# A change to a kernel

A Trainium2 kernel in raw Bass. Each change is traced through the code before it is run; then its result is given, and at the end why.

## The inputs

From the reference program:

~~~python
kernel_name = 'mk_adj_resnorm_d2_adj_256_8a5bd3'
~~~

The reference program's inputs, by name, type and shape:

~~~text
x: float32 [8, 2048, 256]
adj: int32 [2048, 2048]
L0_gnn_Wq: float32 [256, 256]
L0_gnn_bq: float32 [256]
L0_gnn_Wk: float32 [256, 256]
L0_gnn_bk: float32 [256]
L0_gnn_Wv: float32 [256, 256]
L0_gnn_bv: float32 [256]
L0_gnn_Wo: float32 [256, 256]
L0_gnn_bo: float32 [256]
L0_gnn_gamma: float32 [256]
L0_gnn_beta: float32 [256]
L1_gnn_W: float32 [256, 256]
L1_gnn_a: float32 [512, 1]
~~~

## The kernel

This version passes the check below. Parts that the changes do not touch are left out, as marked.

~~~python
from contextlib import ExitStack
import concourse.bass as bass
from concourse import mybir
ALU = mybir.AluOpType
ACT = mybir.ActivationFunctionType
F32 = mybir.dt.float32
BF16 = mybir.dt.bfloat16
I32 = mybir.dt.int32
I8 = mybir.dt.int8
P = 128
HEADS = 4
CLIP = 10.0
EPS = 1e-5
ALPHA = 0.2
BIG = 1.0e38
CW = 512
RING = 8
SEG = 256
def layer0(nc, x, xT, adjT, wqT, wkT, wvT, woT, bq, bk, bv, bo, gamma, beta, x1):
    B, N, F = x.shape
    KB = F // P
    DH = F // HEADS
    PAIRS = HEADS // 2
    JB = N // P
    NC = N // CW
    T = CW // P
    STEPS = NC * JB
    HALF = P // 2
    QUAD = P // HEADS
    HALVES = DH // QUAD
    LIM = CLIP * DH ** 0.5
    SJ = SEG // P
    SEGS = STEPS // SJ
    CSEGS = JB // SJ
    LAG = 2
    AHEAD = RING // SJ
    TO = T // 2
    VU = JB // 2
    assert SJ == 2 and NC == 4 and JB == 16 and B >= 2 and HALVES == 2 and T == 4
    uses = {0: ("k", 3, 0), 1: ("v", 2), 2: ("k", 3, 1), 4: ("v", 3), 5: ("q", 1, 0), 10: ("v", 4), 11: ("q", 1, 1),
            12: ("v", 5), 14: ("v", 6), 16: ("v", 7), 26: ("q", 2, 0), 28: ("q", 2, 1), 32: ("q", 3, 0),
            34: ("q", 3, 1)}
    LAST_Q = 34
    uses.update({JB * c + 6 + 2 * t: ("o", t) for c in range(NC) for t in range(TO)})
    NEXT = {48: ("q", 0, 0), 50: ("q", 0, 1), 52: ("k", 0, 0), 53: ("k", 0, 1), 57: ("k", 1, 0), 58: ("k", 1, 1),
            59: ("v", 0), 60: ("k", 2, 0), 61: ("v", 1), 62: ("k", 2, 1)}
    assert not set(uses) & set(NEXT)
    order = sorted([*uses, *NEXT])
    PRJ = len(order)
    FIRST = len(NEXT)
    LAST = B * PRJ
    def count(b, per, n=0):
        i, s = b
        return i * per + (s * per + n)
    def batch_of(d, b):
        return d[b[0] + b[1]] if b[1] else d[b[0]]
    def following(b):
        return b[0], b[1] + 1
    def back(b, n, per):
        return (b, n) if n >= 0 else ((b[0], b[1] - 1), n + per)
    def use_number(b, n, more):
        skipped = 0 if more else sum(other < n for other in NEXT)
        return count(b, PRJ, FIRST + order.index(n) - skipped)
    def use_at(b, n, more):
        if n in uses:
            return b, uses[n]
        return (following(b), NEXT[n]) if more and n in NEXT else None
    def run(engine, prologue, chunk, tail):
        prologue()
        for c in range(2):
            chunk((0, 0), c, c, True)
        with engine.Fori(0, B - 1) as i:
            for s, c in ((0, 2), (0, 3), (1, 0), (1, 1)):
# ... lines 74 to 77 left out
    with ExitStack() as ctx:
        def sb(name, shape, dt=F32):
            return ctx.enter_context(nc.sbuf_tensor(name, shape, dt))
        def sem(name):
            return ctx.enter_context(nc.semaphore(name))
# ... lines 83 to 116 left out
        sc_ps = ctx.enter_context(nc.psum_tensor("sc_ps", [P, PAIRS, 2, CW], F32))
        ctx_ps = ctx.enter_context(nc.psum_tensor("ctx_ps", [P, HALVES, CW], F32))
        den_ps = ctx.enter_context(nc.psum_tensor("den_ps", [P, CW], F32))
        prj_ps = ctx.enter_context(nc.psum_tensor("prj_ps", [P, CW], F32))
# ... lines 121 to 130 left out
        s_k = sem("k_ready")
        s_v = sem("v_ready")
        s_prj = sem("prj_filled")
        s_prjfree = sem("prj_read")
        s_q = sem("q_ready")
        s_exp = sem("probs_ready")
        s_pv = sem("context_added")
        s_part = sem("first_rows_added")
        s_waited = sem("waits_over")
        s_pool = sem("segment_summed")
        s_den = sem("den_ready")
        s_ln = sem("den_logged")
        s_inv = sem("den_inverted")
        s_norm = sem("segment_normed")
        s_acc = sem("segment_added")
        s_xb = sem("x_plus_bo")
        s_xbeta = sem("x_plus_beta")
        s_bn = [sem("stats_1"), sem("stats_2")]
        s_ag = [sem("mean_var_1"), sem("mean_var_2")]
# ... lines 150 to 153 left out
        s_gam = sem("times_gamma")
        s_z = sem("plus_x")
        s_x1 = [sem("x1_stored0"), sem("x1_stored1")]
        def head_rows(hh):
            return slice(HALF * hh, HALF * hh + HALF)
        def quad(h):
            return slice(QUAD * h, QUAD * h + QUAD)
# ... lines 161 to 164 left out
        def _(sp):
            for w, d in ((wk, wkT), (wv, wvT), (wq, wqT), (wo, woT)):
                sp.dma_start(w[:, :, :], d.rearrange("(k p) o -> p k o", p=P)).then_inc(s_w, 16)
            sp.dma_start(x_cols[:, :, :], xT[0].rearrange("(k p) n -> p k n", p=P)).then_inc(s_xT, 16)
            for i in range(NC * 4):
                if i >= 4:
                    sp.wait_ge(s_flag, 2 * (i - 3))
                sp.dma_start(stage[:, i % 4, :].rearrange("p (a i) -> p a i", a=4),
                             adj_v[i // 4, i % 4]).then_inc(s_adj[i % 4], 16)
            def load_rows(b, c):
                sp.wait_ge(s_xfree, count(b, NC, c + 1))
                sp.dma_start(x_rows[:, c % 2, :, :], batch_of(x, b)[c * CW:(c + 1) * CW, :]
                             .rearrange("(t p) f -> p t f", p=P)).then_inc(s_x[c % 2], 16)
            def store_x1(b, c):
                sp.wait_ge(s_n[1], count(b, NC * T, (c + 1) * T))
                sp.dma_start(batch_of(x1, b)[c * CW:(c + 1) * CW, :].rearrange("(t p) f -> p t f", p=P),
                             res[:, c % 2, :, :]).then_inc(s_x1[c % 2], 16)
            def chunk(b, c, prev, more):
                if prev == 2:
                    store_x1(*back(b, c - 2, NC))
                load_rows(b, c)
                if c == 2 and more:
                    sp.wait_ge(s_prj, use_number(b, LAST_Q, more) + 1)
                    sp.dma_start(x_cols[:, :, :], batch_of(xT, following(b))
                                 .rearrange("(k p) n -> p k n", p=P)).then_inc(s_xT, 16)
            def tail(b):
                store_x1(b, NC - 2)
                store_x1(b, NC - 1)
                for s in s_x1:
                    sp.wait_ge(s, 16 + 16 * B * NC // 2)
            run(sp, lambda: None, chunk, tail)
        @block.gpsimd
        def _(pool):
            pool.memset(ones[:, :], 1.0).then_inc(s_ones, 1)
            pool.memset(minus_half[:, :], -0.5).then_inc(s_ones, 1)
# ... lines 200 to 205 left out
            def inverse_deviation(b, c, which):
                pool.wait_ge(s_ag[which], count(b, NC * T, T * (c + 1)))
                pool.tensor_tensor(var_eps[:, which, :], mv[:, which, :, 1], eps_t[:, :], ALU.add)\
                    .then_inc(s_ve[which], 1)
                pool.wait_ge(s_ve[which], count(b, NC, c + 1))
                pool.tensor_tensor(rstd[:, which, :], var_eps[:, which, :], minus_half[:, :], ALU.pow)\
                    .then_inc(s_pw[which], 1)
                pool.tensor_tensor(less_mean[:, which, :], zeros[:, :], mv[:, which, :, 0], ALU.subtract)\
                    .then_inc(s_pw[which], 1)
                pool.wait_ge(s_pw[which], count(b, 2 * NC, 2 * (c + 1)))
                pool.tensor_tensor(nmr[:, which, :], less_mean[:, which, :], rstd[:, which, :], ALU.mult)\
                    .then_inc(s_rs[which], 1)
            def sum_segment(b, q, p):
                pair = slice(2 * p, 2 * p + 2)
                pool.wait_ge(s_den, count(b, SEGS, q + 1))
                pool.wait_ge(s_exp, count(b, PAIRS * STEPS, PAIRS * (SJ * q + 1) + p + 1))
                pool.tensor_tensor(psums[:, q % 2, pair, :], probs[:, (SJ * q) % RING, pair, :],
                                   probs[:, (SJ * q + 1) % RING, pair, :], ALU.add).then_inc(s_pool, 1)
# ... lines 224 to 232 left out
            def chunk(b, c, prev, more):
                for k in range(CSEGS):
                    q = c * CSEGS + k
                    if prev or k >= 1:
                        sum_segment(*back(b, q - 1, SEGS), 0)
                    if prev or k >= LAG + 1:
                        add_segment(*back(b, q - LAG - 1, SEGS))
                    if prev or k >= 1:
                        sum_segment(*back(b, q - 1, SEGS), 1)
                    if k == 5 and prev:
                        inverse_deviation(*back(b, c - 1, NC), 0)
                    if k == 2 and prev == 2:
                        inverse_deviation(*back(b, c - 2, NC), 1)
            def tail(b):
                sum_segment(b, SEGS - 1, 0)
                add_segment(b, SEGS - LAG - 1)
                sum_segment(b, SEGS - 1, 1)
                inverse_deviation(b, NC - 2, 1)
                for q in range(SEGS - LAG, SEGS):
                    add_segment(b, q)
                inverse_deviation(b, NC - 1, 0)
                inverse_deviation(b, NC - 1, 1)
            run(pool, lambda: None, chunk, tail)
        @block.scalar
        def _(act):
# ... lines 258 to 265 left out
            def take_k(b, c, p):
                act.activation(k_cols[:, p, c * CW:(c + 1) * CW], prj_ps[:, :], ACT.Identity,
                               bias=bk_c[:, p:p + 1]).then_inc(s_k, 1)
                act.wait_ge(s_k, count(b, PAIRS * NC, PAIRS * c + p + 1))
                act.sem_inc(s_prjfree, 1)
            def take_q(b, c, p):
                act.activation(q_cols[:, c % 2, p, :], prj_ps[:, :], ACT.Identity,
                               bias=bq_c[:, p:p + 1]).then_inc(s_q, 1)
                act.wait_ge(s_q, count(b, PAIRS * NC, PAIRS * c + p + 1))
                act.sem_inc(s_prjfree, 1)
            def take_v(b, g):
                act.activation(v_rows[:, 2 * g:2 * g + 2, :], prj_ps[:, :].rearrange("p (t f) -> p t f", f=F),
                               ACT.Copy).then_inc(s_v, 1)
                act.wait_ge(s_v, count(b, VU, g + 1))
                act.sem_inc(s_prjfree, 1)
            def take(of, use, number):
                kind, *which = use
                if kind in "kqv":
                    act.wait_ge(s_prj, number + 1)
                if kind == "v":
                    take_v(of, *which)
                if kind == "k":
                    take_k(of, *which)
                if kind == "q":
                    take_q(of, *which)
            def norm(b, c, t, which):
                if t == 0:
                    act.wait_ge(s_rs[which], count(b, NC, 1 + c + 1))
                    if which == 1:
                        act.wait_ge(s_z, count(b, 2 * NC, 2 * c + 2))
                act.activation(res[:, c % 2, t, :], res[:, c % 2, t, :], ACT.Identity,
                               scale=rstd[:, which, t:t + 1], bias=nmr[:, which, t:t + 1])\
                   .then_inc(s_n[which], 1)
            def invert(b, q):
                act.wait_ge(s_den, count(b, SEGS, 2 + q + 1))
                act.wait_ge(s_norm, count(b, SEGS, q + 1))
                act.activation(inv_den[:, q % 2, :], den_ps[:, :], ACT.Ln).then_inc(s_ln, 1)
                act.wait_ge(s_ln, count(b, SEGS, 1 + q + 1))
                act.activation(inv_den[:, q % 2, :], inv_den[:, q % 2, :], ACT.Exp, scale=-1.0)\
                   .then_inc(s_inv, 1)
            def prologue():
                for u, n in enumerate(NEXT):
                    take((0, 0), NEXT[n], u)
            def exponential(b, n, p):
                pair = slice(2 * p, 2 * p + 2)
                act.wait_ge(s_read, count(b, PAIRS * STEPS, 2 + PAIRS * n + p + 1))
                act.activation(probs[:, n % RING, pair, :], probs[:, n % RING, pair, :], ACT.Exp,
                               scale=DH ** -0.5).then_inc(s_exp, 1)
            def chunk(b, c, prev, more):
                for k in range(CSEGS):
                    n = c * JB + SJ * k
                    first = use_at(b, n, more)
                    second = use_at(b, n + 1, more)
                    exponential(b, n, 0)
                    if prev and k in (6, 7):
                        norm(*back(b, c - 1, NC), 1 + 2 * (k - 6), 0)
                    if prev == 2 and k in (3, 4):
                        norm(*back(b, c - 2, NC), 2 * (k - 3), 1)
                    exponential(b, n, 1)
                    if first:
                        take(*first, use_number(b, n, more))
                    if prev or k >= LAG:
                        invert(*back(b, n // SJ - LAG, SEGS))
                    exponential(b, n + 1, 0)
                    if prev and k in (5, 6):
                        norm(*back(b, c - 1, NC), 2 * (k - 5), 0)
                    if prev == 2 and k in (3, 4):
                        norm(*back(b, c - 2, NC), 2 * (k - 3) + 1, 1)
                    exponential(b, n + 1, 1)
                    if second:
                        take(*second, use_number(b, n + 1, more))
            def tail(b):
                for t in range(T):
                    norm(b, NC - 2, t, 1)
                for q in range(SEGS - LAG, SEGS):
                    invert(b, q)
                for which in range(2):
                    for t in range(T):
                        norm(b, NC - 1, t, which)
            run(act, prologue, chunk, tail)
        @block.tensor
        def _(pe):
# ... lines 348 to 351 left out
            pe.wait_ge(s_ones, 1)
            def project(b, use, number):
                kind, *which = use
                pe.wait_ge(s_prjfree, number + 1)
                if kind == "k":
                    c, p = which
                    for k in range(KB):
                        for g in range(P // QUAD):
                            at = p * P + g * QUAD
                            last = pe.matmul(prj_ps[quad(g), :], wk[:, k, at:at + QUAD],
                                             x_cols[:, k, c * CW:(c + 1) * CW], start=(k == 0), stop=(k == KB - 1))
                if kind == "q":
                    c, p = which
                    for k in range(KB):
                        for g in range(P // QUAD):
                            at = p * P + g * QUAD
                            last = pe.matmul(prj_ps[quad(g), :], wq[:, k, at:at + QUAD],
                                             x_cols[:, k, c * CW:(c + 1) * CW], start=(k == 0), stop=(k == KB - 1))
                if kind == "v":
                    two, = which
                    for t in range(2):
                        for k in range(KB):
                            for g in range(P // QUAD):
                                at = (2 * two + t) * P + g * QUAD
                                last = pe.matmul(prj_ps[quad(g), t * F:(t + 1) * F], x_cols[:, k, at:at + QUAD],
                                                 wv[:, k, :], start=(k == 0), stop=(k == KB - 1))
                if kind == "o":
                    (at, c), two = b, which[0]
                    if two == 0:
                        pe.wait_ge(s_acc, count(at, SEGS, 2 + CSEGS * (c + 1)))
                    for t in range(2):
                        for z in range(HALVES):
                            for g in range(P // QUAD):
                                i = (2 * two + t) * P + g * QUAD
                                last = pe.matmul(prj_ps[quad(g), t * F:(t + 1) * F], ctx_t[:, c % 2, z, i:i + QUAD],
                                                 wo[:, z, :], start=(z == 0), stop=(z == HALVES - 1))
                last.then_inc(s_prj, 1)
            def waited():
                pe.sem_inc(s_waited, 1)
            def scores(b, n, p):
                c, j = divmod(n, JB)
                if j == 0:
                    pe.wait_ge(s_q, count(b, PAIRS * NC, PAIRS * (c + 1)))
                if c == 0 and j % T == 0:
                    pe.wait_ge(s_k, count(b, PAIRS * NC, PAIRS * (j // T + 1)))
                pe.wait_ge(s_read, count(b, PAIRS * STEPS, PAIRS * n + p + 1))
                waited()
                for g in range(P // QUAD):
                    for hh in range(2):
                        rows = head_rows(hh)
                        at = j * P + g * QUAD
                        last = pe.matmul(sc_ps[quad(g), p, hh, :], k_cols[rows, p, at:at + QUAD],
                                         q_cols[rows, c % 2, p, :], start=True, stop=True)
                last.then_inc(s_fill, 1)
            def den_part(q, r, h):
                return pe.matmul(den_ps[quad(h), :], ones[head_rows(r), :], psums[head_rows(r), q % 2, h, :],
                                 start=(r == 0), stop=(r == 1))
            def ctx_part(q, r, z, odd, h, start=False, stop=False):
                n = SJ * q + odd
                at = h * DH + z * QUAD
                return pe.matmul(ctx_ps[quad(h), z, :], v_rows[head_rows(r), n % JB, at:at + QUAD],
                                 probs[head_rows(r), n % RING, h, :], start=start, stop=stop)
            def prj_part(of, use, r, k, g, t, start=False, stop=False):
                kind, *which = use
                rows = head_rows(r)
                if kind == "k":
                    c, p = which
                    at = p * P + g * QUAD
                    return pe.matmul(prj_ps[quad(g), t * F:(t + 1) * F], wk[rows, k, at:at + QUAD],
                                     x_cols[rows, k, c * CW + t * F:c * CW + (t + 1) * F], start=start, stop=stop)
                if kind == "q":
                    c, p = which
                    at = p * P + g * QUAD
                    return pe.matmul(prj_ps[quad(g), t * F:(t + 1) * F], wq[rows, k, at:at + QUAD],
                                     x_cols[rows, k, c * CW + t * F:c * CW + (t + 1) * F], start=start, stop=stop)
                two = which[0]
                at = (2 * two + t) * P + g * QUAD
                if kind == "v":
                    return pe.matmul(prj_ps[quad(g), t * F:(t + 1) * F], x_cols[rows, k, at:at + QUAD],
                                     wv[rows, k, :], start=start, stop=stop)
                return pe.matmul(prj_ps[quad(g), t * F:(t + 1) * F], ctx_t[rows, of[1] % 2, k, at:at + QUAD],
                                 wo[rows, k, :], start=start, stop=stop)
            def contexts_ready(b, q):
                c, k = divmod(q, CSEGS)
                if c == 0:
                    pe.wait_ge(s_v, count(b, VU, k + 1))
                pe.wait_ge(s_norm, count(b, SEGS, q + 2))
                pe.wait_ge(s_exp, count(b, PAIRS * STEPS, PAIRS * SJ * (q + 1)))
                waited()
            def sums_ready(b, q):
                pe.wait_ge(s_pool, count(b, PAIRS * SEGS, PAIRS * (q + 1)))
                pe.wait_ge(s_ln, count(b, SEGS, q + 1))
                waited()
            def other_rows_done(b, q, half):
                pe.wait_ge(s_part, count(b, 2 * SEGS, 2 * q + half + 1))
                waited()
            def pair_alone(b, n, at, q):
                scores(b, n, 0)
                sums_ready(at, q)
                contexts_ready(at, q)
                for h in range(HEADS):
                    den_part(q, 0, h)
                    ctx_part(q, 1, 1, 0, h, start=True)
                for h in range(HEADS):
                    ctx_part(q, 0, 0, 0, h, start=True)
                    last = ctx_part(q, 1, 1, 1, h)
                last.then_inc(s_part, 1)
                scores(b, n, 1)
                other_rows_done(at, q, 0)
                for h in range(HEADS):
                    den = den_part(q, 1, h)
                    last = ctx_part(q, 0, 0, 1, h)
                den.then_inc(s_den, 1)
                last.then_inc(s_part, 1)
                scores(b, n + 1, 0)
                other_rows_done(at, q, 1)
                for h in range(HEADS):
                    ctx_part(q, 0, 1, 0, h)
                    ctx_part(q, 1, 0, 0, h)
                for h in range(HEADS):
                    ctx_part(q, 0, 1, 1, h, stop=True)
                    last = ctx_part(q, 1, 0, 1, h, stop=True)
                last.then_inc(s_pv, 1)
                scores(b, n + 1, 1)
            def pair_with(b, n, at, q, of, use, number):
                scores(b, n, 0)
                sums_ready(at, q)
                pe.wait_ge(s_prjfree, number + 1)
                waited()
                if use == ("o", 0):
                    pe.wait_ge(s_acc, count(of[0], SEGS, 2 + CSEGS * (of[1] + 1)))
                    waited()
                for h in range(HEADS):
                    den_part(q, 0, h)
                    prj_part(of, use, 1, 0, h, 0, start=True)
                for h in range(HEADS):
                    prj_part(of, use, 1, 0, h, 1)
                contexts_ready(at, q)
                for h in range(HEADS):
                    ctx_part(q, 0, 0, 0, h, start=True)
                    prj_part(of, use, 1, 1, h, 0)
                for h in range(HEADS):
                    last = prj_part(of, use, 1, 1, h, 1)
                last.then_inc(s_part, 1)
                scores(b, n, 1)
                other_rows_done(at, q, 0)
                for h in range(HEADS):
                    prj_part(of, use, 0, 0, h, 0)
                    last = den_part(q, 1, h)
                for h in range(HEADS):
                    prj_part(of, use, 0, 0, h, 1)
                last.then_inc(s_den, 1)
                for h in range(HEADS):
                    prj_part(of, use, 0, 1, h, 0)
                    ctx_part(q, 1, 1, 0, h, start=True)
                for h in range(HEADS):
                    last = prj_part(of, use, 0, 1, h, 1, stop=True)
                last.then_inc(s_prj, 1)
                for h in range(HEADS):
                    ctx_part(q, 0, 0, 1, h)
                    last = ctx_part(q, 1, 1, 1, h)
                last.then_inc(s_part, 1)
                scores(b, n + 1, 0)
                other_rows_done(at, q, 1)
                for h in range(HEADS):
                    ctx_part(q, 0, 1, 0, h)
                    ctx_part(q, 1, 0, 0, h)
                for h in range(HEADS):
                    ctx_part(q, 0, 1, 1, h, stop=True)
                    last = ctx_part(q, 1, 0, 1, h, stop=True)
                last.then_inc(s_pv, 1)
                scores(b, n + 1, 1)
            def context(b, q):
                contexts_ready(b, q)
                for n in range(SJ * q, SJ * q + SJ):
                    for z in range(HALVES):
                        for h in range(HEADS):
                            at = h * DH + z * QUAD
                            last = pe.matmul(ctx_ps[quad(h), z, :], v_rows[:, n % JB, at:at + QUAD],
                                             probs[:, n % RING, h, :], start=(n % SJ == 0), stop=(n % SJ == SJ - 1))
                last.then_inc(s_pv, 1)
            def denominator(b, q):
                sums_ready(b, q)
                for h in range(HEADS):
                    last = pe.matmul(den_ps[quad(h), :], ones[:, :], psums[:, q % 2, h, :], start=True, stop=True)
                last.then_inc(s_den, 1)
            def prologue():
                pe.wait_ge(s_bo, HALVES)
# ... lines 540 to 547 left out
            def chunk(b, c, prev, more):
                for k in range(CSEGS):
                    n = c * JB + SJ * k
                    at, q = back(b, n // SJ - LAG, SEGS)
                    first = use_at(b, n, more)
                    second = use_at(b, n + 1, more)
                    if n == min(NEXT) and more:
                        pe.wait_ge(s_xT, count(b, 16, 32))
                    if first and first[1][0] == "o":
                        number = use_number(b, n, more)
                        if prev:
                            first = back(b, c - 1, NC), first[1]
                        else:
                            if first[1][1] == 0:
                                pe.wait_ge(s_prjfree, number + 1)
                                pe.sem_inc(s_prj, TO)
                            first = None
                    if not prev and k < LAG:
                        for i in (n, n + 1):
                            for p in range(PAIRS):
                                scores(b, i, p)
                            if i == n and first:
                                project(*first, use_number(b, n, more))
                    elif first:
                        pair_with(b, n, at, q, *first, use_number(b, n, more))
                    else:
                        pair_alone(b, n, at, q)
                    if second:
                        project(*second, use_number(b, n + 1, more))
            def tail(b):
                for q in range(SEGS - LAG, SEGS):
                    denominator(b, q)
                    context(b, q)
                for t in range(TO):
                    project((b, NC - 1), ("o", t), LAST + t)
            run(pe, prologue, chunk, tail)
        @block.vector
        def _(dve):
# ... lines 586 to 599 left out
            def normalise(b, q):
                c, k = divmod(q, CSEGS)
                dve.wait_ge(s_inv, count(b, SEGS, q + 1))
                dve.wait_ge(s_pv, count(b, SEGS, AHEAD + q + 1))
                if k == 0:
                    to = ctx_t[:, c % 2, :, :]
                else:
                    dve.wait_ge(s_acc, count(b, SEGS, q + 1))
                    to = seg_ctx[:, q % 2, :, :]
                dve.tensor_tensor(to, ctx_ps[:, :, :], inv_den[:, q % 2, :][:, None, :].broadcast_to([P, HALVES, CW]),
                                  ALU.mult).then_inc(s_norm, 1)
            def add_bo(b, c, half):
                two = slice(2 * half, 2 * half + 2)
                if half == 0:
                    dve.wait_ge(s_x[c % 2], count(b, 16 * (NC // 2), 16 * (c // 2 + 1)))
                    dve.wait_ge(s_x1[c % 2], count(b, 16 * (NC // 2), 16 * (c // 2 + 1)))
                dve.tensor_tensor(res[:, c % 2, two, :], x_rows[:, c % 2, two, :],
                                  bo_r[:, None, :].broadcast_to([P, 2, F]), ALU.add).then_inc(s_xb, 1)
            def add_beta(b, c, half):
                two = slice(2 * half, 2 * half + 2)
                dve.wait_ge(s_xb, count(b, 2 * NC, 2 * c + 2))
                dve.tensor_tensor(x_rows[:, c % 2, two, :], x_rows[:, c % 2, two, :],
                                  beta_r[:, None, :].broadcast_to([P, 2, F]), ALU.add).then_inc(s_xbeta, 1)
            def add_projection(b, c, two, number):
                dve.wait_ge(s_prj, number + 1)
                dve.wait_ge(s_xb, count(b, 2 * NC, 2 * c + 2))
                dve.tensor_tensor(res[:, c % 2, 2 * two:2 * two + 2, :], prj_ps[:, :].rearrange("p (t f) -> p t f", f=F),
                                  res[:, c % 2, 2 * two:2 * two + 2, :], ALU.add).then_inc(s_prjfree, 1)
                dve.wait_ge(s_prjfree, 1 + number + 1)
                for t in (2 * two, 2 * two + 1):
                    dve.bn_stats(bn[:, 0, t, :], res[:, c % 2, t, :]).then_inc(s_bn[0], 1)
            def stats(b, c, t):
                dve.wait_ge(s_z, count(b, 2 * NC, 2 * c + 1 + t // 2))
                dve.bn_stats(bn[:, 1, t, :], res[:, c % 2, t, :]).then_inc(s_bn[1], 1)
            def variance(b, c, which):
                dve.wait_ge(s_bn[which], count(b, NC * T, T * (c + 1)))
                dve.wait_ge(s_rs[which], count(b, NC, 1 + c))
                dve.memset(tick[:, :], 0.0)
                for t in range(T):
                    dve.bn_aggr(mv[:, which, t, :], bn[:, which, t, :]).then_inc(s_ag[which], 1)
            def times_gamma(b, c, half):
                two = slice(2 * half, 2 * half + 2)
                dve.wait_ge(s_n[0], count(b, NC * T, T * c + 2 * (half + 1)))
                dve.tensor_tensor(res[:, c % 2, two, :], res[:, c % 2, two, :],
                                  gamma_r[:, None, :].broadcast_to([P, 2, F]), ALU.mult).then_inc(s_gam, 1)
            def add_x(b, c, half):
                two = slice(2 * half, 2 * half + 2)
                dve.wait_ge(s_gam, count(b, 2 * NC, 2 * c + 1 + half))
                dve.wait_ge(s_xbeta, count(b, 2 * NC, 2 * c + 1 + half))
                dve.tensor_tensor(res[:, c % 2, two, :], res[:, c % 2, two, :],
                                  x_rows[:, c % 2, two, :], ALU.add).then_inc(s_z, 1)
                if half == 1:
                    dve.wait_ge(s_z, count(b, 2 * NC, 2 * c + 2))
                    dve.sem_inc(s_xfree, 1)
# ... lines 654 to 662 left out
            def prologue():
# ... lines 664 to 667 left out
                dve.wait_ge(s_flag, 2 * NC * 4)
            def clip(b, n, p):
                c, j = divmod(n, JB)
                pair = slice(2 * p, 2 * p + 2)
                dve.wait_ge(s_fill, count(b, PAIRS * STEPS, PAIRS * n + p + 1))
                if p == 0 and n % SJ == 0:
                    dve.wait_ge(s_pv, count(b, SEGS, n // SJ + 1))
                dve.scalar_tensor_tensor(
                    out=probs[:, n % RING, pair, :], in0=sc_ps[:, p, :, :], scalar=-LIM,
                    in1=clip_hi[:, j, c * CW:(c + 1) * CW][:, None, :].broadcast_to([P, 2, CW]),
                    op0=ALU.max, op1=ALU.min).then_inc(s_read, 1)
            def chunk(b, c, prev, more):
                before = back(b, c - 1, NC)
                for k in range(CSEGS):
                    n = c * JB + SJ * k
                    clip(b, n, 0)
                    if prev == 2 and k == 0:
                        stats(*back(b, c - 2, NC), 0)
                        stats(*back(b, c - 2, NC), 1)
                    if prev and k == 1:
                        add_bo(*before, 0)
                    if prev and k == 2:
                        add_beta(*before, 0)
                    if prev and k == 7:
                        add_x(*before, 0)
                    clip(b, n, 1)
                    if prev == 2 and k == 0:
                        stats(*back(b, c - 2, NC), 2)
                        stats(*back(b, c - 2, NC), 3)
                    if prev and k == 1:
                        add_bo(*before, 1)
                    if prev == 2 and k == 1:
                        variance(*back(b, c - 2, NC), 1)
                    if prev and k == 2:
                        add_beta(*before, 1)
                    used = use_at(b, n, more)
                    if used:
                        of, (kind, *which) = used
                        if kind == "o" and prev:
                            add_projection(*before, *which, use_number(b, n, more))
                        if kind == "o" and not prev and which[0] == TO - 1:
                            dve.wait_ge(s_prj, use_number(b, n, more) + 1)
                            dve.sem_inc(s_prjfree, TO)
                    if prev and k == 4:
                        variance(*before, 0)
                    if prev and k in (6, 7):
                        times_gamma(*before, k - 6)
                    if prev and k == 7:
                        add_x(*before, 1)
                    clip(b, n + 1, 0)
                    if prev or k >= LAG:
                        normalise(*back(b, n // SJ - LAG, SEGS))
                    clip(b, n + 1, 1)
            def tail(b):
                c = NC - 1
                for t in range(T):
                    stats(b, c - 1, t)
                add_bo(b, c, 0)
                add_bo(b, c, 1)
                variance(b, c - 1, 1)
                add_beta(b, c, 0)
                add_beta(b, c, 1)
                for q in range(SEGS - LAG, SEGS):
                    normalise(b, q)
                for t in range(TO):
                    add_projection(b, c, t, LAST + t)
                variance(b, c, 0)
                for half in range(2):
                    times_gamma(b, c, half)
                for half in range(2):
                    add_x(b, c, half)
                for t in range(T):
                    stats(b, c, t)
                variance(b, c, 1)
            run(dve, prologue, chunk, tail)
def layer1(nc, x1, adjT, W, a, out):
    B, N, F = x1.shape
    KB = F // P
    JB = N // P
    NC = N // CW
    T = CW // P
    STEPS = NC * JB
    ERING = 8
    AHEAD = 3
    LRING = 4
    OUT_BANKS = 6
    TU, WU, SU = KB * NC, JB, NC
    USES = TU + WU + SU
    uses_at = [1 + u for u in range(TU)] + [10 + 27 * j // JB for j in range(JB)] \
        + [37 + 2 * c for c in range(NC)]
    TAKEN = 4
    assert len(uses_at) == USES and uses_at[-1] + TAKEN < STEPS - AHEAD
    def uses_in(n):
        return [u for u, at in enumerate(uses_at) if at == n]
    assert NC * T == JB and B % 2 == 0 and B >= 4
    LATE = 3
    def max_at(j):
        return 17 + 27 * j // JB
    ROWS_AT = (53, 55, 57, 59)
    def count(b, per, n=0):
        i, s = b
        return i * (2 * per) + (s * per + n)
    def of_batch(d, b):
        i, s = b
        return d.rearrange("(i s) n f -> i s n f", s=2)[i + s // 2, s % 2]
    def following(b):
        return b[0], b[1] + 1
    def chunk_before(b, c):
        return (b, c - 1) if c else ((b[0], b[1] - 1), NC - 1)
# ... lines 777 to 788 left out
    with ExitStack() as ctx:
        def sb(name, shape, dt=F32):
            return ctx.enter_context(nc.sbuf_tensor(name, shape, dt))
        def sem(name):
            return ctx.enter_context(nc.semaphore(name))
# ... lines 794 to 826 left out
        prep_ps = ctx.enter_context(nc.psum_tensor("prep_ps", [P, 2, CW], F32))
        out_ps = ctx.enter_context(nc.psum_tensor("out_ps", [P, OUT_BANKS, CW], F32))
# ... lines 829 to 869 left out
            def load_x(b):
                sp.dma_start(x_in[:, :, :], of_batch(x1, b).rearrange("(j p) f -> p j f", p=P)).then_inc(s_x, 16)
            def load_chunk(b, c):
                sp.dma_start(x_res[:, c % 2, :, :], of_batch(x1, b)[c * CW:(c + 1) * CW, :]
                             .rearrange("(t p) f -> p t f", p=P)).then_inc(s_xr[c % 2], 16)
            def store_chunk(b, c):
                sp.wait_ge(s_y, count(b, NC * T, T * (c + 1)))
                sp.dma_start(of_batch(out, b)[c * CW:(c + 1) * CW, :].rearrange("(t p) f -> p t f", p=P),
                             h[:, c % 2, :, :]).then_inc(s_st[c % 2], 16)
# ... lines 879 to 902 left out
            def tail(b):
                store_chunk(b, NC - 1)
                for s in s_st:
                    sp.wait_ge(s, 16 + 16 * B * NC // 2)
# ... lines 907 to 921 left out
            def inverse_deviation(b, c):
                pool.wait_ge(s_ve, count(b, NC, c + 1))
                pool.tensor_tensor(rstd[:, :], var_eps[:, :], minus_half[:, :], ALU.pow).then_inc(s_pw, 1)
# ... lines 925 to 938 left out
            def tail(b):
                inverse_deviation(b, NC - 1)
            run(pool, steps, prologue, tail)
        def bank(c, t):
            return (4 * (c % 2) + t) if t < 2 else t
        BANK_ORDER = (2, 3, 0, 1)
# ... lines 945 to 949 left out
            def take(b, u):
                p = b[1] % 2
                act.wait_ge(s_prep, count(b, USES, u + 1))
                if u < TU:
                    dst = x_cols[:, u // NC, (u % NC) * CW:(u % NC + 1) * CW]
                    src = prep_ps[:, u % 2, :]
                elif u < TU + WU:
                    dst = wh[:, p, u - TU, 0:F + 1]
                    src = prep_ps[:, u % 2, 0:F + 1]
                else:
                    c = u - TU - WU
                    dst = s_row[:, c * CW:(c + 1) * CW]
                    src = prep_ps[:, u % 2, :]
                act.activation(dst, src, ACT.Copy).then_inc(s_prepread, 1)
# ... lines 964 to 981 left out
            def exp_h(b, c):
                act.wait_ge(s_h, count(b, NC * T, 2 * T + T * (c + 1)))
                act.activation(neg[:, :, :], h[:, c % 2, :, :], ACT.Relu, scale=-1.0).then_inc(s_min, 1)
                act.wait_ge(s_min, count(b, NC, c + 1))
                act.activation(neg[:, :, :], neg[:, :, :], ACT.Exp, scale=-1.0).then_inc(s_en, 1)
            def norm_h(b, c, t):
                if t == 0:
                    act.wait_ge(s_rs, count(b, NC, c + 1))
                act.activation(h[:, c % 2, t, :], h[:, c % 2, t, :], ACT.Identity,
                               scale=rstd[:, t:t + 1], bias=nmr[:, t:t + 1]).then_inc(s_y, 1)
            def prologue():
                for u in range(USES):
                    take((0, 0), u)
                for n in range(AHEAD):
                    sides((0, 0), n)
# ... lines 997 to 1014 left out
            def tail(b):
                scale_h(b, NC - 1)
                exp_h(b, NC - 1)
                for t in range(T):
                    norm_h(b, NC - 1, t)
# ... lines 1020 to 1048 left out
            def prologue():
                for u in range(USES):
                    prepare((0, 0), u)
# ... lines 1052 to 1101 left out
            def fifths(b):
                p = b[1] % 2
                dve.wait_ge(s_prepread, count(b, USES, 2 + TU + WU))
                dve.tensor_scalar(s_fifth[:, p, :], wh[:, p, :, 0], ALPHA, None, ALU.mult)\
                   .then_inc(s_fifths, 1)
# ... lines 1107 to 1132 left out
            def invert(b, c):
                dve.wait_ge(s_mm, count(b, STEPS, ERING + (c + 1) * JB))
                for t in BANK_ORDER:
                    dve.reciprocal(rden[:, c % 2, t:t + 1], out_ps[:, bank(c, t), F:F + 1]).then_inc(s_rd, 1)
            def elu(b, c):
                dve.wait_ge(s_en, count(b, NC, c + 1))
                dve.scalar_tensor_tensor(out=h[:, c % 2, :, :], in0=h[:, c % 2, :, :], scalar=0.0,
                                         in1=neg[:, :, :], op0=ALU.max, op1=ALU.add).then_inc(s_elu, 1)
            def residual(b, c):
                dve.wait_ge(s_elu, count(b, NC, c + 1))
                dve.wait_ge(s_xr[c % 2], count(b, 16 * (NC // 2), 16 * (c // 2 + 1)))
                dve.scalar_tensor_tensor(out=h[:, c % 2, :, :], in0=h[:, c % 2, :, :], scalar=-1.0,
                                         in1=x_res[:, c % 2, :, :], op0=ALU.add, op1=ALU.add).then_inc(s_r, 1)
            def stats(b, c, t):
                dve.wait_ge(s_r, count(b, NC, c + 1))
                dve.bn_stats(bn[:, t, :], h[:, c % 2, t, :]).then_inc(s_bn, 1)
            def variance(b, c):
                dve.wait_ge(s_bn, count(b, NC * T, T * (c + 1)))
                dve.memset(tick[:, :], 0.0)
                for t in range(T):
                    dve.bn_aggr(mv[:, t, :], bn[:, t, :]).then_inc(s_ag, 1)
                dve.wait_ge(s_ag, count(b, NC * T, T * (c + 1)))
                dve.tensor_scalar(var_eps[:, :], mv[:, :, 1], EPS, None, ALU.add).then_inc(s_ve, 1)
            def offset(b, c):
                dve.wait_ge(s_pw, count(b, NC, c + 1))
                dve.scalar_tensor_tensor(out=nmr[:, :], in0=mv[:, :, 0], scalar=-1.0, in1=rstd[:, :],
                                         op0=ALU.mult, op1=ALU.mult).then_inc(s_rs, 1)
# ... lines 1160 to 1212 left out
            def tail(b):
                c = NC - 1
                invert(b, c)
                elu(b, c)
                residual(b, c)
                for t in range(T):
                    stats(b, c, t)
                variance(b, c)
                offset(b, c)
            run(dve, steps, prologue, tail)
def build(nc, x, xT, adjT, wqT, wkT, wvT, woT, bq, bk, bv, bo, gamma, beta, W, a, out):
    x1 = nc.dram_tensor("x1", tuple(x.shape), F32, kind="Internal").ap()
    layer0(nc, x, xT, adjT, wqT, wkT, wvT, woT, bq, bk, bv, bo, gamma, beta, x1)
    layer1(nc, x1, adjT, W, a, out)
def kernel(x, adj, L0_gnn_Wq, L0_gnn_bq, L0_gnn_Wk, L0_gnn_bk, L0_gnn_Wv, L0_gnn_bv, L0_gnn_Wo, L0_gnn_bo,
# ... lines 1228 to 1242 left out
    args = [nc.dram_tensor(f"in_{name}", v.shape, mybir.dt.from_np(v.dtype), kind="ExternalInput").ap()
            for name, v in arrays.items()]
    out = nc.dram_tensor("out_0", x.shape, F32, kind="ExternalOutput").ap()
# ... lines 1246 to 1249 left out
~~~

## The check

Each version is built for the chip and then run in the instruction-level simulator with its race detector on. The run must end, and the outputs must be finite and agree with the reference within bounds. A version can fail by a data race, a semaphore race, a deadlock, NaN or inf, wrong values, a read of memory that it has not written, or a refusal by the build. The simulator fills memory that was never written with NaN and refuses most reads of bytes that still belong to an earlier tile.

## Change 1, to the kernel above

~~~diff
--- before.py
+++ after.py
@@ -37,16 +37,17 @@
     TO = T // 2
     VU = JB // 2
     assert SJ == 2 and NC == 4 and JB == 16 and B >= 2 and HALVES == 2 and T == 4
-    uses = {0: ("k", 3, 0), 1: ("v", 2), 2: ("k", 3, 1), 4: ("v", 3), 5: ("q", 1, 0), 10: ("v", 4), 11: ("q", 1, 1),
-            12: ("v", 5), 14: ("v", 6), 16: ("v", 7), 26: ("q", 2, 0), 28: ("q", 2, 1), 32: ("q", 3, 0),
+    uses = {0: ("v", 2), 1: ("k", 3, 0), 2: ("k", 3, 1), 3: ("q", 1, 0), 4: ("v", 3), 9: ("q", 1, 1), 10: ("v", 4),
+            12: ("v", 5), 14: ("v", 6), 16: ("v", 7), 18: ("q", 2, 0), 20: ("q", 2, 1), 32: ("q", 3, 0),
             34: ("q", 3, 1)}
     LAST_Q = 34
     uses.update({JB * c + 6 + 2 * t: ("o", t) for c in range(NC) for t in range(TO)})
-    NEXT = {48: ("q", 0, 0), 50: ("q", 0, 1), 52: ("k", 0, 0), 53: ("k", 0, 1), 57: ("k", 1, 0), 58: ("k", 1, 1),
-            59: ("v", 0), 60: ("k", 2, 0), 61: ("v", 1), 62: ("k", 2, 1)}
+    NEXT = {48: ("q", 0, 0), 50: ("q", 0, 1), 52: ("k", 0, 0), 57: ("k", 0, 1), 58: ("k", 1, 0), 59: ("v", 0),
+            60: ("k", 1, 1), 61: ("v", 1), 62: ("k", 2, 0), 63: ("k", 2, 1)}
     assert not set(uses) & set(NEXT)
     order = sorted([*uses, *NEXT])
     PRJ = len(order)
+    SECOND = [n for n in order if n % 2]
     FIRST = len(NEXT)
     LAST = B * PRJ
     def count(b, per, n=0):
@@ -61,6 +62,9 @@
     def use_number(b, n, more):
         skipped = 0 if more else sum(other < n for other in NEXT)
         return count(b, PRJ, FIRST + order.index(n) - skipped)
+    def second_number(b, n, more):
+        skipped = 0 if more else sum(other < n for other in NEXT if other % 2)
+        return count(b, len(SECOND), SECOND.index(n) - skipped)
     def use_at(b, n, more):
         if n in uses:
             return b, uses[n]
@@ -137,6 +141,8 @@
         s_pv = sem("context_added")
         s_part = sem("first_rows_added")
         s_waited = sem("waits_over")
+        s_stored = sem("stores_begun")
+        s_part2 = sem("first_rows_of_second_projection_added")
         s_pool = sem("segment_summed")
         s_den = sem("den_ready")
         s_ln = sem("den_logged")
@@ -177,16 +183,17 @@
                              .rearrange("(t p) f -> p t f", p=P)).then_inc(s_x[c % 2], 16)
             def store_x1(b, c):
                 sp.wait_ge(s_n[1], count(b, NC * T, (c + 1) * T))
+                sp.sem_inc(s_stored, 1)
                 sp.dma_start(batch_of(x1, b)[c * CW:(c + 1) * CW, :].rearrange("(t p) f -> p t f", p=P),
                              res[:, c % 2, :, :]).then_inc(s_x1[c % 2], 16)
             def chunk(b, c, prev, more):
-                if prev == 2:
-                    store_x1(*back(b, c - 2, NC))
-                load_rows(b, c)
                 if c == 2 and more:
                     sp.wait_ge(s_prj, use_number(b, LAST_Q, more) + 1)
                     sp.dma_start(x_cols[:, :, :], batch_of(xT, following(b))
                                  .rearrange("(k p) n -> p k n", p=P)).then_inc(s_xT, 16)
+                load_rows(b, c)
+                if prev == 2:
+                    store_x1(*back(b, c - 2, NC))
             def tail(b):
                 store_x1(b, NC - 2)
                 store_x1(b, NC - 1)
@@ -241,7 +248,7 @@
                         sum_segment(*back(b, q - 1, SEGS), 1)
                     if k == 5 and prev:
                         inverse_deviation(*back(b, c - 1, NC), 0)
-                    if k == 2 and prev == 2:
+                    if k == 3 and prev == 2:
                         inverse_deviation(*back(b, c - 2, NC), 1)
             def tail(b):
                 sum_segment(b, SEGS - 1, 0)
@@ -318,22 +325,22 @@
                     second = use_at(b, n + 1, more)
                     exponential(b, n, 0)
                     if prev and k in (6, 7):
-                        norm(*back(b, c - 1, NC), 1 + 2 * (k - 6), 0)
-                    if prev == 2 and k in (3, 4):
-                        norm(*back(b, c - 2, NC), 2 * (k - 3), 1)
+                        norm(*back(b, c - 1, NC), 2 * (k - 6), 0)
+                    if prev == 2 and k in (4, 5):
+                        norm(*back(b, c - 2, NC), 2 * (k - 4), 1)
                     exponential(b, n, 1)
                     if first:
                         take(*first, use_number(b, n, more))
                     if prev or k >= LAG:
                         invert(*back(b, n // SJ - LAG, SEGS))
                     exponential(b, n + 1, 0)
-                    if prev and k in (5, 6):
-                        norm(*back(b, c - 1, NC), 2 * (k - 5), 0)
-                    if prev == 2 and k in (3, 4):
-                        norm(*back(b, c - 2, NC), 2 * (k - 3) + 1, 1)
-                    exponential(b, n + 1, 1)
+                    if prev and k in (6, 7):
+                        norm(*back(b, c - 1, NC), 2 * (k - 6) + 1, 0)
+                    if prev == 2 and k in (4, 5):
+                        norm(*back(b, c - 2, NC), 2 * (k - 4) + 1, 1)
                     if second:
                         take(*second, use_number(b, n + 1, more))
+                    exponential(b, n + 1, 1)
             def tail(b):
                 for t in range(T):
                     norm(b, NC - 2, t, 1)
@@ -521,6 +528,71 @@
                     last = ctx_part(q, 1, 0, 1, h, stop=True)
                 last.then_inc(s_pv, 1)
                 scores(b, n + 1, 1)
+            def pair_with_two(b, n, at, q, of, use, number, of2, use2, number2, nth):
+                scores(b, n, 0)
+                sums_ready(at, q)
+                pe.wait_ge(s_prjfree, number + 1)
+                waited()
+                for h in range(HEADS):
+                    den_part(q, 0, h)
+                    prj_part(of, use, 1, 0, h, 0, start=True)
+                for h in range(HEADS):
+                    prj_part(of, use, 1, 0, h, 1)
+                contexts_ready(at, q)
+                for h in range(HEADS):
+                    ctx_part(q, 0, 0, 0, h, start=True)
+                    prj_part(of, use, 1, 1, h, 0)
+                for h in range(HEADS):
+                    last = prj_part(of, use, 1, 1, h, 1)
+                last.then_inc(s_part, 1)
+                scores(b, n, 1)
+                other_rows_done(at, q, 0)
+                for h in range(HEADS):
+                    prj_part(of, use, 0, 0, h, 0)
+                    last = den_part(q, 1, h)
+                for h in range(HEADS):
+                    prj_part(of, use, 0, 0, h, 1)
+                last.then_inc(s_den, 1)
+                for h in range(HEADS):
+                    prj_part(of, use, 0, 1, h, 0)
+                    ctx_part(q, 1, 1, 0, h, start=True)
+                for h in range(HEADS):
+                    last = prj_part(of, use, 0, 1, h, 1, stop=True)
+                last.then_inc(s_prj, 1)
+                for h in range(HEADS):
+                    ctx_part(q, 0, 0, 1, h)
+                    last = ctx_part(q, 1, 1, 1, h)
+                last.then_inc(s_part, 1)
+                scores(b, n + 1, 0)
+                other_rows_done(at, q, 1)
+                pe.wait_ge(s_prjfree, number2 + 1)
+                waited()
+                for h in range(HEADS):
+                    ctx_part(q, 0, 1, 0, h)
+                    prj_part(of2, use2, 1, 0, h, 0, start=True)
+                for h in range(HEADS):
+                    prj_part(of2, use2, 1, 0, h, 1)
+                for h in range(HEADS):
+                    ctx_part(q, 0, 1, 1, h, stop=True)
+                    prj_part(of2, use2, 1, 1, h, 0)
+                for h in range(HEADS):
+                    last = prj_part(of2, use2, 1, 1, h, 1)
+                last.then_inc(s_part2, 1)
+                scores(b, n + 1, 1)
+                pe.wait_ge(s_part2, nth + 1)
+                waited()
+                for h in range(HEADS):
+                    prj_part(of2, use2, 0, 0, h, 0)
+                    ctx_part(q, 1, 0, 0, h)
+                for h in range(HEADS):
+                    prj_part(of2, use2, 0, 0, h, 1)
+                for h in range(HEADS):
+                    prj_part(of2, use2, 0, 1, h, 0)
+                    last = ctx_part(q, 1, 0, 1, h, stop=True)
+                last.then_inc(s_pv, 1)
+                for h in range(HEADS):
+                    last = prj_part(of2, use2, 0, 1, h, 1, stop=True)
+                last.then_inc(s_prj, 1)
             def context(b, q):
                 contexts_ready(b, q)
                 for n in range(SJ * q, SJ * q + SJ):
@@ -568,11 +640,16 @@
                                 scores(b, i, p)
                             if i == n and first:
                                 project(*first, use_number(b, n, more))
+                    elif first and second:
+                        pair_with_two(b, n, at, q, *first, use_number(b, n, more),
+                                      *second, use_number(b, n + 1, more), second_number(b, n + 1, more))
+                        continue
                     elif first:
                         pair_with(b, n, at, q, *first, use_number(b, n, more))
                     else:
                         pair_alone(b, n, at, q)
                     if second:
+                        pe.sem_inc(s_part2, 1)
                         project(*second, use_number(b, n + 1, more))
             def tail(b):
                 for q in range(SEGS - LAG, SEGS):
@@ -682,24 +759,26 @@
                     n = c * JB + SJ * k
                     clip(b, n, 0)
                     if prev == 2 and k == 0:
+                        times_gamma(*back(b, c - 2, NC), 1)
+                    if prev == 2 and k == 1:
+                        add_x(*back(b, c - 2, NC), 1)
+                    if prev == 2 and k == 2:
+                        stats(*back(b, c - 2, NC), 2)
+                        stats(*back(b, c - 2, NC), 3)
+                    if prev and k == 3:
+                        add_bo(*before, 1)
+                    if prev and k == 5:
+                        variance(*before, 0)
+                    clip(b, n, 1)
+                    if prev == 2 and k == 0:
+                        add_x(*back(b, c - 2, NC), 0)
+                    if prev == 2 and k == 1:
                         stats(*back(b, c - 2, NC), 0)
                         stats(*back(b, c - 2, NC), 1)
-                    if prev and k == 1:
+                    if prev and k == 2:
                         add_bo(*before, 0)
-                    if prev and k == 2:
-                        add_beta(*before, 0)
-                    if prev and k == 7:
-                        add_x(*before, 0)
-                    clip(b, n, 1)
-                    if prev == 2 and k == 0:
-                        stats(*back(b, c - 2, NC), 2)
-                        stats(*back(b, c - 2, NC), 3)
-                    if prev and k == 1:
-                        add_bo(*before, 1)
-                    if prev == 2 and k == 1:
+                    if prev == 2 and k == 2:
                         variance(*back(b, c - 2, NC), 1)
-                    if prev and k == 2:
-                        add_beta(*before, 1)
                     used = use_at(b, n, more)
                     if used:
                         of, (kind, *which) = used
@@ -708,18 +787,19 @@
                         if kind == "o" and not prev and which[0] == TO - 1:
                             dve.wait_ge(s_prj, use_number(b, n, more) + 1)
                             dve.sem_inc(s_prjfree, TO)
-                    if prev and k == 4:
-                        variance(*before, 0)
-                    if prev and k in (6, 7):
-                        times_gamma(*before, k - 6)
+                    if prev and k in (5, 6):
+                        add_beta(*before, k - 5)
                     if prev and k == 7:
-                        add_x(*before, 1)
+                        times_gamma(*before, 0)
                     clip(b, n + 1, 0)
                     if prev or k >= LAG:
                         normalise(*back(b, n // SJ - LAG, SEGS))
                     clip(b, n + 1, 1)
             def tail(b):
                 c = NC - 1
+                times_gamma(b, c - 1, 1)
+                for half in range(2):
+                    add_x(b, c - 1, half)
                 for t in range(T):
                     stats(b, c - 1, t)
                 add_bo(b, c, 0)
~~~

### Trace

1. Hunks in order.
 - `uses`/`NEXT` reassign projections to step numbers; `SECOND` lists the odd ones.
 - `second_number` numbers them. `s_stored`, `s_part2` are new.
 - SP: `sem_inc(s_stored)`, and `x_cols` load, `load_rows`, `store_x1` now run in that order.
 - Pool: `inverse_deviation(.., 1)` moves from k=2 to k=3.
 - ACT: norms move (which 1 at k=4,5; which 0 at k=6,7), and `take(second)` precedes `exponential(b, n + 1, 1)`.
 - PE: new `pair_with_two` (banks den, ctx z0/z1, prj); other second projections do `pe.sem_inc(s_part2, 1)`.
 - DVE: residual/norm work on `res`, `x_rows`, `bn`, `mv` is moved, with half 1 of gamma and both `add_x` halves in the following chunk; the tail gains them.

2. Numbering. Sorted: 0,1,2,3,4,6,8,9,10,12,14,16,18,20,22,24,32,34,38,40,48,50,52,54,56,57..63. That is 32 keys, 10 in NEXT, as before, with no collision. Total uses are 10 + 22B + 10(B-1) = 32B, so `LAST = B * PRJ` agrees with the tail. Without `more`, "o" at 54 and 56 skip 48, 50, 52, and order.index counts the same three. Closed.

3. s_part2. SECOND = 1,3,9,57,59,61,63, seven per batch. First batch, chunk 0: steps 1, 3 (branch `k < LAG`) and 9 (first is None, `pair_alone`) each run `sem_inc`, value 3. At 57, nth = 3, wait 4, met only by the matmul's own increment. Next batch, step 1: nth = 7, wait 8. With `more` false 57,59,61,63 do not occur and nothing is skipped below 57. Each wait needs all increments so far: closed.

4. Is each projected operand safe to overwrite and ready in time?
 - k_cols is one buffer. k(0,0) at 52: its readers are n=48..51, and ACT takes it after `exponential(52, 1)`, hence after their scores. k(1,0) at 58, k(1,1) at 60: readers 52..55. k(2,0) at 62 and k(2,1) at 63: readers 56..59. k(3,·) at 1, 2: readers end at 63, needed at j=12. The order matches `PAIRS * c + p + 1`.
 - q_cols has two slots. q(2,·) at 18, 20 overwrites slot 0, last read at n=15; q(3,·) at 32, 34 overwrites slot 1, last read at 31; q(1,·) at 3, 9 overwrites slot 1, last read at the previous 63.
 - v(2) at 0 and v(3) at 4 are needed by segments 2 and 3 at PE steps 8 and 10; old segments 26, 27 ended by 56..59. v(7) at 16 is needed at 18.
 - `x_cols` reload waits for use 34, and only "o" follows until 48, where PE waits on `s_xT`. Closed.

5. Accumulation in `pair_with_two`. Context pieces (r,z,odd): (0,0,0) start, (1,1,0) start, (0,0,1), (1,1,1), (0,1,0), (0,1,1) stop, (1,0,0), (1,0,1) stop: all eight once. Second projection: starts on t=0 in each quadrant, clearing the whole bank's bits there; t=1's first matmul then overwrites, which the Trainium skill's PSUM page gives as the `first_mm` zero region. Later pieces add. Values are right.

6. Can r=0 and r=1 matmuls meet in one bank and quadrant? The same page warns that different row tiles must not. Phase one: den r0, prj r1, z0 r0. `other_rows_done(at, q, 0)`. Phase two: prj r0, den r1, z1 r1, z0 r0. `other_rows_done(at, q, 1)`. Phase three: z1 r0, second prj r1, the latter after `s_prjfree`. `pe.wait_ge(s_part2, nth + 1)`. Phase four: second prj r0, z0 r1; z1 is untouched. The next segment's z0/z1 starts wait for `s_norm`, den for `s_ln`, prj for `s_prjfree`. Matmuls complete in program order per the TensorE page, so `s_pv` on (1,0,1) also covers z1. Closed.

7. Missing wait for ("o", 0)? `pair_with_two` lacks the `s_acc` wait. Partners of odd steps are 0,2,8,56,58,60,62; among "o" only 8 and 56, both ("o", 1). The wait was done at 6 or 54 in `pair_with`. Closed. In the first chunk, step 6 gives `s_prj` two increments for adjacent uses 6, 8; DVE releases both at 8, and `project` at 9 waits for them.

8. Deadlock through the late `s_pv`? DVE waits for it after `clip(b, n + 1, 0)`. PE must first pass `scores(b, n + 1, 1)`, needing only `clip(b, n, 1)`: done. PE's `number2 + 1` needs ACT `take(first)`, after `exponential(b, n, 1)`, or DVE `add_projection`, before `clip(b, n + 1, 0)`. ACT's second take waits for the final `s_prj`, none of whose waits involves `exponential(b, n + 1, 1)`. Step 57: number 10+25=35, first taken gives prjfree 36 = number2+1 met. No cycle.

9. DVE/ACT/Pool moves. For chunk c-1 in chunk c: `add_bo` k=2,3; projections k=3,4 (their `s_xb` 2c'+2 is met at k=3's first slot); `variance` 0 at k=5; Pool k=5; norms k=6,7; `times_gamma` 0 at k=7 needs norms 0,1 from k=6. `add_beta` at k=5,6 follows both `add_bo`. Next chunk: gamma 1 at k=0 needs norms 2,3, issued at ACT k=7, which wait on nothing later in DVE; `add_x` 0 at k=0, 1 at k=1; stats k=1,2; variance 1 at k=2; Pool k=3; norms k=4,5; store.

10. Are rstd/nmr overwritten while norms read? Which 0: gamma half 1 waits for all four `s_n[0]` before the next variance 0. Which 1: `add_bo(*before, 0)` precedes variance 1 at k=2 and waits for the store of c-3, which waited for its four `s_n[1]`. `bn[:, 1]` rewriting is ordered through gamma 1's wait on ACT, which had passed `s_rs[1]`. Closed.

11. SP reorder. `load_rows(c)` waits for `s_xfree` from `add_x(c-2, 1)` at DVE k=1; its data are used in chunk c+1. `store_x1(c-2)` waits for ACT k=5 and feeds `add_bo(c)` in chunk c+1. The `x_cols` wait in front at c=2 needs only PE step 34. No circle. `s_stored` has no waiter.

12. Tail. gamma 1 and both `add_x` for chunk 2 use norms from ACT chunk 3, k=7; stats and `add_bo` then `variance(b, c - 1, 1)` release Pool, then ACT's four norms. The semaphore totals complete. `run` and `add_segment` are partly left out; `add_segment`'s place is unchanged.

13. Weighing: no fault found. The riskiest new access is the second projection's r=0 half onto prj_ps, closed by `pe.wait_ge(s_part2, nth + 1)`. The forecast is a pass, with some residual doubt about the unseen lines.

Verdict before the run: it passes the check (chance of passing: 87 in 100).

### Result

The version passed the check. It also gave the right result on a Trainium2 chip.

## Why change 1 passed

A near version deadlocked:

~~~text
DeadlockException: Deadlock detected!
simulate(): machine quiescent with 41 timeline(s) still parked — deadlock:
  core 0 I-10845: parked on SemWait { wait: SyncWait { sync_type: semaphore, id: 112, ant_name: Some("slot_filled"), wait_mode: sem_ge_imm, wait_value: Some(1), wait_reg: None }, receive_overhead_ns: 11 }
  core 0 I-1162: parked on SemWait { wait: SyncWait { sync_type: semaphore, id: 114, ant_name: Some("k_ready"), wait_mode: sem_ge_imm, wait_value: Some(5), wait_reg: None }, receive_overhead_ns: 4 }
[cut]
~~~

From that version to this one:

~~~diff
--- before.py
+++ after.py
@@ -44,5 +44,5 @@
     uses.update({JB * c + 6 + 2 * t: ("o", t) for c in range(NC) for t in range(TO)})
     NEXT = {48: ("q", 0, 0), 50: ("q", 0, 1), 52: ("k", 0, 0), 57: ("k", 0, 1), 58: ("k", 1, 0), 59: ("v", 0),
-            60: ("k", 2, 0), 61: ("v", 1), 62: ("k", 1, 1), 63: ("k", 2, 1)}
+            60: ("k", 1, 1), 61: ("v", 1), 62: ("k", 2, 0), 63: ("k", 2, 1)}
     assert not set(uses) & set(NEXT)
     order = sorted([*uses, *NEXT])
~~~

`take_k` keeps one count for all key projections: each activation adds 1 to `s_k`, then ACT itself runs `act.wait_ge(s_k, count(b, PAIRS * NC, PAIRS * c + p + 1))`. The value depends on `c` and `p`, so the pieces must be taken in the order of `PAIRS * c + p`. This rule comes from the code.

The ACT prologue walks `NEXT` in its written order. Here the key entries are (0,0), (0,1), (1,0), (1,1), (2,0), (2,1): increments 1 to 6 meet waits 1 to 6. (3,0) and (3,1) follow at steps 1 and 2 and wait for 7 and 8.

In the near version (2,0) stood at 60 and (1,1) at 62. The fourth increment brings `s_k` to 4, yet ACT waits for 5. The fifth can only come from the (1,1) take further down the same queue. That matches `k_ready` parked with `wait_value: Some(5)`; I-1162 is likely that wait. PE's printed waits on `s_k` have even values in the first batch. The `slot_filled` wait for 1 is likely the first `clip`, starved behind it. Swapping the two entries is the whole difference. Run: the pass in the simulator, and the right result on a Trainium2 chip.

The trace in hindsight. The forecast was right. No step that carries the forecast proves false; step 12 is loose in one detail, since `add_x` half 0 of chunk 2 rests on norms 0 and 1, which ACT issues at k=6, not k=7. Step 4 decided it: "The order matches `PAIRS * c + p + 1`" is the property the near version broke, though the trace states it without listing the six values and ranks `s_part2` as the riskiest place instead. Steps 3, 6, 8 and 10 recount correctly: seven odd uses, waits 4 and 8, number 35 against 36. Steps 9, 11 and 12 lean partly on left-out lines, `run` and the start values of semaphores such as `s_xfree`; the result settles that doubt for this version's checked run.

To carry over. When a change reorders work whose wait value is computed from its indices while the increments are anonymous, list the pieces in issue order and compare each running count with its wait, the prologue included.
